# A change to a kernel

A Trainium2 kernel in raw Bass. Each change is traced through the code before it is run; then its result is given, and at the end why.

## The inputs

From the reference program:

~~~python
kernel_name = 'mk_macaron_d1_jaxref_r8_6b4119'
~~~

The reference program's inputs, by name, type and shape:

~~~text
L0_attn_x: float32 [4, 512, 128]
L0_attn_Wq: float32 [64, 64]
L0_attn_Wk: float32 [64, 64]
L0_attn_Wv: float32 [64, 64]
L0_attn_Wo: float32 [128, 64]
L0_attn_bo: float32 [128]
L0_ffn_Wq: float32 [128, 128]
L0_ffn_Wk_c: float32 [128, 32]
L0_ffn_Wv_c: float32 [128, 32]
L0_ffn_Wk: float32 [32, 128]
L0_ffn_Wv: float32 [32, 128]
L0_ffn_Wo: float32 [128, 128]
L0_ffn_W_shared_in: float32 [128, 512]
L0_ffn_W_shared_out: float32 [256, 128]
L0_ffn_W1_shared: float32 [128, 512]
L0_ffn_W2_experts: float32 [8, 256, 128]
L0_ffn_Wg_gate: float32 [128, 2]
L0_ffn_We_gate: float32 [128, 8]
L0_ffn_group_bias: float32 [2]
L0_ffn_expert_bias: float32 [8]
L0_ffn_norm1_w: float32 [128]
L0_ffn_norm2_w: float32 [128]
~~~

## The kernel

This version passes the check below. Parts that the changes do not touch are left out, as marked.

~~~python
from contextlib import ExitStack
import concourse.bass as bass
from concourse import mybir
import numpy as np
F32 = mybir.dt.float32
BF16 = mybir.dt.bfloat16
ALU = mybir.AluOpType
ACT = mybir.ActivationFunctionType
AX = mybir.AxisListType
B, S, C = 4, 512, 128
TT = S // 128
H = 16
HH = H // 2
G4 = H // 4
LAYERS = 3
UNITS = LAYERS * B
E_GRP, EPG = 2, 4
E = E_GRP * EPG
HID = 256
DC = 32
LN_EPS, RMS_EPS = 1e-5, 1e-6
PARTS = 3
COL = 32
VW = 9
ONE_COL = 8
AUG_RING = 3
MAX_RING, EXP_RING = 3, 2
TILES = H * TT
VECTOR_SPLITS = {0}
VECTOR_EXPERTS = {UNITS - 1}
P_RING = 2
def is_ffn(u):
    return u // B != 1
def ffn_index(u):
    return u if u < B else (B if u < 2 * B else u - B)
def before(u):
    return u - 1 if is_ffn(u - 1) else u - 1 - B
def head_dim(u):
    return C // H if is_ffn(u) else C // 2 // H
def product_rows(u):
    return head_dim(u) * PARTS * PARTS
def stack_dmas(u):
    return 2 * PARTS + 1 + (product_rows(u) < product_rows(0))
class Banks:
    def __init__(self):
        self.uses = [0] * (2 + MAX_RING + EXP_RING)
        self.order = list(range(len(self.uses)))
    def take(self, count, free):
        taken = []
        for _ in range(count):
            bank = next(i for i in self.order if i < free)
            self.order.remove(bank)
            self.order.append(bank)
            self.uses[bank] += 1
            taken.append((bank, self.uses[bank] - 1))
        return taken
PREP = {"norm_stats": [5], "norm_apply": [7], "x_transpose": [10], "qk_project": [14, 26], "qk_split": [19, 27],
        "v_project": [16], "stack": [26, 44]}
PREP_SECOND = {"norm_stats": [0], "norm_apply": [10], "x_transpose": [13], "qk_project": [13, 30],
               "qk_split": [26, 43], "v_project": [27], "stack": [28, 62]}
PREP_ATTN = {"norm_stats": [5], "norm_apply": [7], "x_transpose": [11], "qk_project": [14, 26], "qk_split": [22, 40],
             "v_project": [15], "stack": [26, 56]}
POST = {"heads_out": [1, 3, 4, 5], "heads_transpose": [7], "out_project": [9], "rms_stats": [13, 61],
# ... lines 64 to 66 left out
POST_ATTN = {"heads_out": [2, 2, 3, 3], "heads_transpose": [8], "out_project": [10], "attn_out": [12]}
POST_LAST_BUT_ONE = {"heads_out": [3, 3, 5, 5], "heads_transpose": [8], "out_project": [9], "rms_stats": [11, 61],
# ... lines 69 to 71 left out
POST_LAST = {"heads_out": [3, 3, 4, 4], "heads_transpose": [7], "out_project": [8], "rms_stats": [10],
             "rms_apply1": [10], "x1_transpose": [13], "logits": [15], "mlp_up": [14, 18, 23, 27],
             "router": [17, 18, 18, 24, 26, 26, 28, 30], "shared_out": [28],
             "expert": [36, 36, 37, 42, 43, 43, 48, 52]}
MAX_LATE = 15
ROWS_LATE = [5, 5]
WEIGH_LATE = 2
def prep_steps(u):
    at = PREP_SECOND if u == 1 else PREP if is_ffn(u) else PREP_ATTN
    steps = [(at[name][0], (name, u)) for name in ("norm_stats", "norm_apply", "x_transpose")]
    steps += [(at["qk_project"][0], ("qk_project", u, 0)), (at["qk_split"][0], ("qk_split", u, 0)),
              (at["v_project"][0], ("v_project", u)),
              (at["qk_project"][1], ("qk_project", u, 1)), (at["qk_split"][1], ("qk_split", u, 1))]
    return steps + [(at["stack"][qk], ("stack", u, qk)) for qk in range(2)]
def post_steps(u):
    at = POST_LAST if u == UNITS - 1 else POST_LAST_BUT_ONE if u == UNITS - 2 else POST if is_ffn(u) else POST_ATTN
    def several(name):
        return [(place, (name, u, i)) for i, place in enumerate(at[name])]
# ... lines 90 to 100 left out
ONE_BANK = {"x_transpose", "qk_project", "v_project", "heads_transpose", "out_project", "x1_transpose", "logits", "shared_out",
            "expert", "max_rows", "heads_out"}
TWO_BANKS = {"mlp_up"}
def plan():
    order = []
    first_place = -2 * TILES
    places = [[] for _ in range((UNITS + 5) * TILES)]
    def put(place, *step):
        places[place - first_place].append(step)
    for i in range(UNITS * TILES):
        put(i, "exp_scores", i // TILES, i % TILES // 4, i % 4)
    for u in range(UNITS):
        start = (u - 1) * TILES + MAX_LATE
        for m in range(TILES):
            put(start + m, "max_scores", u, m // TT, m % TT)
        for half in range(2):
            end = start + TILES // 2 * (half + 1) - 1
            put(end, "max_parts", u, half)
            put(end + ROWS_LATE[half], "max_rows", u, half)
        for s in range(TILES // 4):
            late = u * TILES + 4 * s + 3 + WEIGH_LATE
            put(late, "weigh_v", u, s)
            if s % TT == TT - 1:
                put(late, "heads_evacuate", u, s // TT)
    for t in range(-2, UNITS + 1):
        side = []
        if 0 <= t - 1:
            side += post_steps(t - 1)
        if t + 2 < UNITS:
            side += prep_steps(t + 2)
        for place, step in side:
            put(t * TILES + place, *step)
    banks = Banks()
    out = []
    max_end = (UNITS - 1) * TILES + MAX_LATE
    exp_end = UNITS * TILES
    for place, steps in enumerate(places, first_place):
        free = 2 + MAX_RING * (place >= max_end) + EXP_RING * (place >= exp_end)
        for step in steps:
            name, u = step[0], step[1]
            use = banks.take(2 if name in TWO_BANKS else 1 if name in ONE_BANK else 0, free)
            out.append((name, u, step[2:], use))
    return out
def macaron(nc, x, w, out):
    steps = plan()
    with ExitStack() as ctx:
        def sb(name, shape, dt=F32):
            return ctx.enter_context(nc.sbuf_tensor(name, shape, dt))
        def sem(name):
            return ctx.enter_context(nc.semaphore(name))
        X = sb("X", [128, B, TT, C])
# ... lines 152 to 158 left out
        q_aug = sb("q_aug", [128, AUG_RING, H, S], BF16)
        k_aug = sb("k_aug", [128, AUG_RING, H, S], BF16)
        v_aug = sb("v_aug", [128, AUG_RING, TT, H * VW])
        maxes = sb("maxes", [128, 2, 2, TT, HH])
        max_rest = sb("max_rest", [128, TT, HH])
        max_parts = sb("max_parts", [128, TT, PARTS, HH], BF16)
        maxT = sb("maxT", [PARTS * HH, S], BF16)
        probs = sb("probs", [128, P_RING, 4, S])
        heads = sb("heads", [128, G4, S])
        denom = sb("denom", [128, TT, H])
# ... lines 169 to 218 left out
        identb = sb("identb", [128, 128], BF16)
        power = sb("power", [128, TT])
        ones_row = sb("ones_row", [PARTS, 1, S], BF16)
        order0 = sb("order0", [128, TT, EPG])
        ps_max = ctx.enter_context(nc.psum_tensor("ps_max", [128, MAX_RING, S], F32))
        ps_exp = ctx.enter_context(nc.psum_tensor("ps_exp", [128, EXP_RING, S], F32))
        ps_out = ctx.enter_context(nc.psum_tensor("ps_out", [128, S], F32))
        ps = ctx.enter_context(nc.psum_tensor("ps", [128, 2, S], F32))
        scratch = nc.dram_tensor("qk_parts", [2, 2, PARTS, C // H, H, S], BF16, kind="Internal").ap()
        scratch_max = nc.dram_tensor("max_parts_rows", [2, PARTS, HH, S], BF16, kind="Internal").ap()
        early_loaded = sem("early_loaded")
        late_loaded = sem("late_loaded")
        x_loaded = sem("x_loaded")
        fused_done = sem("fused_done")
        fused_copied = sem("fused_copied")
        ones_set = sem("ones_set")
        aug_cleared = sem("aug_cleared")
        tables_loaded = sem("tables_loaded")
        identb_set = sem("identb_set")
        x0_loaded = sem("x0_loaded")
# ... lines 239 to 242 left out
        bank_full = [sem(f"bank_full{i}") for i in range(len(spare))]
        bank_free = [sem(f"bank_free{i}") for i in range(len(spare))]
        stats_done = sem("stats_done")
        rstd_done = sem("rstd_done")
# ... lines 247 to 249 left out
        aug_loaded = [sem(f"aug_loaded{i}") for i in range(AUG_RING)]
        max_full = sem("max_full")
        max_done = sem("max_done")
        max_split = sem("max_split")
        maxT_stored = sem("maxT_stored")
        max_loaded = [sem("max_loaded0"), sem("max_loaded1")]
        exp_full = sem("exp_full")
        exp_done = sem("exp_done")
        out_done = sem("out_done")
# ... lines 259 to 291 left out
        EARLY, LATE = 16 * len(early), 16 * len(late)
        scale = float(np.float32(1) / np.sqrt(np.float32(C // H)))
        uses = {(name, u, *args): use for name, u, args, use in steps}
        def pe_done(engine, *step):
            i, n = uses[step][-1]
            engine.wait_ge(bank_full[i], n + 1)
        def stacked(engine, u):
            engine.wait_ge(aug_loaded[u % AUG_RING], 16 * sum(stack_dmas(v) for v in range(u % AUG_RING, u + 1, AUG_RING)))
        def taken(engine, *step):
            for i, n in uses[step]:
                engine.wait_ge(bank_free[i], n + 1)
        block = ctx.enter_context(nc.Block())
        def experts_added(engine, u):
            if u in VECTOR_EXPERTS:
                for t in range(TT):
                    taken(engine, "expert", u, t, 1)
            else:
                engine.wait_ge(expert_added, TT * (ffn_index(u) + 1))
        def split(eng, seq, own_wait, u, qk):
            rows = H * head_dim(u)
            q = qf[0:rows, :]
            taken(eng, "qk_project", u, qk)
            if is_ffn(u):
                seq(eng.tensor_tensor(rope_s[:, :], rope_s[:, :], sinT[:, :], ALU.mult))
                own_wait()
                if u + qk:
                    eng.wait_ge(part_done, PARTS * (2 * u + qk))
                seq(eng.tensor_tensor(q, rope_c[:, :], rope_s[:, :], ALU.add))
                own_wait()
            if u:
                eng.wait_ge(parts_stored[qk], PARTS * 16 * u)
            h, m, l = (parts[0:rows, qk, c, :] for c in range(PARTS))
            n = PARTS * (2 * u + qk)
            eng.tensor_copy(h, q).then_inc(part_done, 1)
            eng.wait_ge(part_done, n + 1)
            seq(eng.tensor_tensor(rest[0:rows, :], q, h, ALU.subtract))
            own_wait()
            eng.tensor_copy(m, rest[0:rows, :]).then_inc(part_done, 1)
            eng.wait_ge(part_done, n + 2)
            eng.tensor_tensor(l, rest[0:rows, :], m, ALU.subtract).then_inc(part_done, 1)
        @block.sync
        def _(sp):
            sp.dma_start(X[:, 0, :, :], x[0].rearrange("(t p) c -> p t c", p=128)).then_inc(x0_loaded, 16)
            for to, of in early[1::2]:
                sp.dma_start(to, of).then_inc(early_loaded, 16)
            for to, of in ((cosT, w["cosT"]), (sinT, w["sinT"])):
                sp.dma_start(to[:, :], of).then_inc(tables_loaded, 16)
            for b in range(1, B):
                sp.dma_start(X[:, b, :, :], x[b].rearrange("(t p) c -> p t c", p=128)).then_inc(x_loaded, 16)
            for to, of in late:
                sp.dma_start(to, of).then_inc(late_loaded, 16)
            for name, u, args, use in steps:
                d, r, f = head_dim(u), u % AUG_RING, ffn_index(u)
                rows = H * d
                if name == "qk_split":
                    qk, = args
                    if u >= 2 and qk == 0:
                        stacked(sp, u - 2)
                    for c in range(PARTS):
                        sp.wait_ge(part_done, PARTS * (2 * u + qk) + c + 1)
                        sp.dma_start(scratch[u % 2, qk, c, 0:d, :, :].rearrange("d h n -> h d n"),
                                     parts[0:rows, qk, c, :]).then_inc(parts_stored[qk], 16)
                elif name == "stack":
                    qk, = args
                    sp.wait_ge(parts_stored[qk], PARTS * 16 * (u + 1))
                    if u < 2:
                        sp.wait_ge(aug_cleared, u + 1)
                    if u >= AUG_RING:
                        sp.wait_ge(exp_full, TILES * (u - AUG_RING + 1))
                    aug = (q_aug, k_aug)[qk]
                    v = scratch[u % 2, qk, :, 0:d, :, :]
                    for s in range(PARTS):
                        of = v if qk else v[s:s + 1].to_broadcast([PARTS, d, H, S])
                        sp.dma_start(aug[PARTS * d * s:PARTS * d * (s + 1), r, :, :], of).then_inc(aug_loaded[r], 16)
                    if qk:
                        p0 = product_rows(u)
                        sp.dma_start(k_aug[p0:p0 + PARTS, r, :, :], ones_row[:, :, :].to_broadcast([PARTS, H, S]))\
                            .then_inc(aug_loaded[r], 16)
                        if p0 < product_rows(0):
                            n = product_rows(0) - p0
                            sp.dma_start(k_aug[p0 + PARTS:p0 + PARTS + n, r, :, :],
                                         k_aug[128 - n:128, r, :, :]).then_inc(aug_loaded[r], 16)
                elif name == "max_rows":
                    half, = args
                    taken(sp, "max_rows", u, half)
                    if u:
                        sp.wait_ge(max_loaded[half], 16 * u)
                    sp.dma_start(scratch_max[half].rearrange("c h n -> (c h) n"), maxT[:, :]).then_inc(maxT_stored, 16)
                    sp.wait_ge(maxT_stored, 16 * (2 * u + half + 1))
                    p0 = product_rows(u)
                    sp.dma_start(q_aug[p0:p0 + PARTS, r, half * HH:(half + 1) * HH, :],
                                 scratch_max[half]).then_inc(max_loaded[half], 16)
                elif name == "unit_out" and u // B == LAYERS - 1:
                    b = u % B
                    sp.wait_ge(x_done, u + 1)
                    sp.dma_start(out[b].rearrange("(t p) c -> p t c", p=128), X[:, b, :, :]).then_inc(stored, 16)
                elif name == "finish":
                    t, = args
                    sp.wait_ge(finished, t + 1)
                    sp.dma_start(out[u % B, t * 128:(t + 1) * 128, :], X[:, u % B, t, :]).then_inc(stored, 16)
            sp.wait_ge(stored, 16 * (B - 1 + TT))
        @block.tensor
        def _(pe):
            def bank(use):
                i, n = use
                if n:
                    pe.wait_ge(bank_free[i], n)
                elif 2 <= i < 2 + MAX_RING:
                    pe.wait_ge(max_done, UNITS * TILES)
                elif i >= 2:
                    pe.wait_ge(exp_done, UNITS * TILES)
                return spare[i]
            pe.wait_ge(early_loaded, EARLY)
            for i in range(2):
                pe.matmul(ps_out[:, i * C:(i + 1) * C], kcT[:, i, :], kv2[:, i, :], start=True, stop=True).then_inc(fused_done, 1)
            for name, u, args, use in steps:
                d, r, b, f, ffn = head_dim(u), u % AUG_RING, u % B, ffn_index(u), is_ffn(u)
                rows = H * d
                if name == "x_transpose":
                    pe.wait_ge(src_done, u + 1)
                    o = bank(use[0])
                    for t in range(TT):
                        mm = pe.transpose(o[0:rows, t * 128:(t + 1) * 128], src[:, b, t, 0:rows], ident[:, :])
                    mm.then_inc(bank_full[use[0][0]], 1)
                elif name == "qk_project":
                    qk, = args
# ... lines 418 to 420 left out
                    pe.matmul(bank(use[0])[0:rows, :], (wq, wk)[qk][:, :] if ffn else awq[:, qk, :], xT[0:rows, :],
                              start=True, stop=True).then_inc(bank_full[use[0][0]], 1)
                elif name == "v_project":
                    taken(pe, "x_transpose", u)
                    o = bank(use[0])
                    wv_ = wv[:, :] if ffn else awq[:, 2, :]
                    for t in range(TT):
                        mm = pe.matmul(o[:, t * rows:(t + 1) * rows], xT[0:rows, t * 128:(t + 1) * 128], wv_,
                                       start=True, stop=True)
                    mm.then_inc(bank_full[use[0][0]], 1)
                elif name == "max_scores":
                    h, qt = args
                    n, k = u * TILES + h * TT + qt, product_rows(u)
                    if h == 0 and qt == 0:
                        stacked(pe, u)
                    if n >= MAX_RING:
                        pe.wait_ge(max_done, n - MAX_RING + 1)
                    pe.matmul(ps_max[:, n % MAX_RING, :], q_aug[0:k, r, h, qt * 128:(qt + 1) * 128],
                              k_aug[0:k, r, h, :], start=True, stop=True).then_inc(max_full, 1)
                elif name == "max_rows":
                    half, = args
                    pe.wait_ge(max_split, 2 * u + half + 1)
                    if u + half == 0:
                        pe.wait_ge(identb_set, 1)
                    o = bank(use[0]).bitcast(BF16)
                    for t in range(TT):
                        mm = pe.transpose(o[0:PARTS * HH, t * 128:(t + 1) * 128],
                                          max_parts[:, t, :, :].rearrange("p c h -> p (c h)"), identb[:, :])
                    mm.then_inc(bank_full[use[0][0]], 1)
                elif name == "exp_scores":
                    s, c = args
                    kt, h = s % TT, 4 * (s // TT) + c
                    n = u * TILES + 4 * s + c
                    if h % HH == 0 and kt == 0:
                        pe.wait_ge(max_loaded[h // HH], 16 * (u + 1))
                    if n >= EXP_RING:
                        pe.wait_ge(exp_done, n - EXP_RING + 1)
                    pe.matmul(ps_exp[:, n % EXP_RING, :], k_aug[:, r, h, kt * 128:(kt + 1) * 128],
                              q_aug[:, r, h, :], start=True, stop=True).then_inc(exp_full, 1)
                elif name == "weigh_v":
                    s, = args
                    g, kt, n = s // TT, s % TT, u * 16 + s
# ... lines 463 to 467 left out
                    for c in range(4):
                        h = 4 * g + c
                        mm = pe.matmul(ps_out[COL * c:COL * c + VW, :], v_aug[:, r, kt, h * VW:(h + 1) * VW],
                                       probs[:, n % P_RING, c, :], start=(kt == 0), stop=(kt == TT - 1))
                    mm.then_inc(out_done, 1)
                elif name == "heads_out":
                    t, = args
# ... lines 475 to 479 left out
                    for g in range(G4):
                        mm = pe.transpose(o[:, g * 128:(g + 1) * 128], heads[:, g, t * 128:(t + 1) * 128], ident[:, :])
                    mm.then_inc(bank_full[use[0][0]], 1)
                elif name == "heads_transpose":
                    taken(pe, "heads_out", u, TT - 1)
                    o = bank(use[0])
                    for t in range(TT):
                        mm = pe.transpose(o[0:rows, t * 128:(t + 1) * 128], attn[:, t, 0:rows], ident[:, :])
                    mm.then_inc(bank_full[use[0][0]], 1)
                elif name == "out_project":
                    taken(pe, "heads_transpose", u)
                    o = bank(use[0])
                    for t in range(TT):
                        mm = pe.matmul(o[:, t * C:(t + 1) * C], attnT[0:rows, t * 128:(t + 1) * 128],
                                       wo[:, :] if ffn else awo[:, :], start=True, stop=True)
                    mm.then_inc(bank_full[use[0][0]], 1)
                elif name == "x1_transpose":
                    pe.wait_ge(x1_done, f + 1)
                    o = bank(use[0])
                    for t in range(TT):
                        mm = pe.transpose(o[:, t * 128:(t + 1) * 128], src[:, b, t, :], ident[:, :])
                    mm.then_inc(bank_full[use[0][0]], 1)
                elif name == "logits":
                    taken(pe, "x1_transpose", u)
# ... lines 504 to 533 left out
        def _(dve):
            own = [0]
            def seq(ins):
                own[0] += 1
                ins.then_inc(dve_seq, 1)
            def own_wait():
                dve.wait_ge(dve_seq, own[0])
            def full(use):
                i, n = use
                dve.wait_ge(bank_full[i], n + 1)
                return spare[i]
            dve.wait_ge(x0_loaded, 16)
            for name, u, args, use in steps:
# ... lines 547 to 563 left out
                elif name == "norm_apply":
                    dve.wait_ge(rstd_done, u + 1)
                    own_wait()
                    dve.wait_ge(stats_done, u + 1)
# ... lines 568 to 577 left out
                elif name == "qk_project" and ffn:
                    qk, = args
                    if u + qk:
                        dve.wait_ge(part_done, PARTS * (2 * u + qk))
                    o = full(use[0])
                    if u + qk == 0:
# ... lines 584 to 588 left out
                elif name == "max_scores":
                    h, qt = args
                    n = u * TILES + h * TT + qt
                    if h == 0 and qt == 0 and u >= 2:
                        dve.wait_ge(max_split, 2 * (u - 1))
                    dve.wait_ge(max_full, n + 1)
                    dve.tensor_reduce(maxes[:, u % 2, h // HH, qt, h % HH:h % HH + 1], ps_max[:, n % MAX_RING, :],
                                      AX.X, ALU.max).then_inc(max_done, 1)
                elif name == "heads_out":
                    t, = args
# ... lines 599 to 631 left out
                elif name == "router":
# ... lines 633 to 636 left out
                    elif k == 4:
                        dve.wait_ge(router_act, f + 1)
                        dve.tensor_reduce(e_sum[:, :, :], ez[:, :, 0:EPG], AX.X, ALU.add).then_inc(router_dve, 1)
                    elif k == 6:
                        dve.wait_ge(router_pool, 4 * f + 3)
# ... lines 642 to 657 left out
                elif name == "expert":
# ... lines 659 to 673 left out
                    else:
# ... lines 675 to 677 left out
                        dve.tensor_tensor(prod[:, n % 2, half, :, :], o,
                                          gate[:, t, half * EPG:(half + 1) * EPG].unsqueeze(2)
                                          .to_broadcast([128, EPG, C]), ALU.mult).then_inc(bank_free[use[0][0]], 1)
                elif name == "rms_apply2":
                    dve.wait_ge(rms_done, 2 * f + 2)
# ... lines 683 to 688 left out
                elif name == "finish":
# ... lines 690 to 693 left out
                    own_wait()
                    dve.tensor_tensor(X[:, b, t, :], X[:, b, t, :], src[:, b, t, :], ALU.add).then_inc(finished, 1)
        @block.scalar
        def _(act):
            def full(use):
                i, n = use
                act.wait_ge(bank_full[i], n + 1)
                return spare[i]
            for to, of in early[0::2]:
                act.dma_start(to, of).then_inc(early_loaded, 16)
            act.wait_ge(early_loaded, EARLY)
            act.activation(identb[:, :], ident[:, :], ACT.Copy).then_inc(identb_set, 1)
            act.wait_ge(ones_set, 1)
            for name, u, args, use in steps:
# ... lines 708 to 714 left out
                elif name == "qk_project" and not ffn:
                    qk, = args
                    act.wait_ge(part_done, PARTS * (2 * u + qk))
                    ins = act.activation(qf[0:rows, :], full(use[0])[0:rows, :], ACT.Copy)
                    ins.then_inc(bank_free[use[0][0]], 1)
                elif name == "v_project":
                    if u >= AUG_RING:
                        act.wait_ge(out_done, 16 * (u - AUG_RING + 1))
                    to = v_aug[:, r, :, :].rearrange("p t (h e) -> p (t h) e", e=VW)[:, :, 0:d]
                    ins = act.activation(to, full(use[0])[:, 0:TT * rows].rearrange("p (m e) -> p m e", e=d), ACT.Copy)
                    ins.then_inc(bank_free[use[0][0]], 1)
                elif name == "max_rows":
                    half, = args
                    if u + half:
                        act.wait_ge(maxT_stored, 16 * (2 * u + half))
                    n = PARTS * HH
                    ins = act.activation(maxT[:, :], full(use[0]).bitcast(BF16)[0:n, 0:S], ACT.Copy)
                    ins.then_inc(bank_free[use[0][0]], 1)
                elif name == "exp_scores":
                    s, c = args
                    n, step = u * TILES + 4 * s + c, u * 16 + s
                    act.wait_ge(exp_full, n + 1)
                    if c == 0 and step >= P_RING:
                        act.wait_ge(out_done, step - P_RING + 1)
                    act.activation(probs[:, step % P_RING, c, :], ps_exp[:, n % EXP_RING, :], ACT.Exp,
                                   scale=scale).then_inc(exp_done, 1)
                elif name == "heads_evacuate":
                    g, = args
                    act.wait_ge(out_done, u * 16 + TT * (g + 1))
                    if u:
                        pe_done(act, "heads_out", u - 1, TT - 1)
                    act.activation(heads[:, g, :], ps_out[:, :], ACT.Copy).then_inc(heads_done, 1)
                elif name == "heads_transpose":
                    if u:
# ... lines 749 to 778 left out
                elif name == "mlp_up":
                    c, = args
                    if f:
                        pe_done(act, *(("shared_out", before(u)) if c < 2 else ("expert", before(u), TT - 1, 1)))
                    act.activation(hidden[:, c, :], full(use[0]), ACT.Tanh, scale=0.5).then_inc(tanh_done, 1)
        @block.gpsimd
        def _(pool):
            own = [0]
            def seq(ins):
                own[0] += 1
                ins.then_inc(pool_seq, 1)
                return ins
            def own_wait():
                pool.wait_ge(pool_seq, own[0])
# ... lines 793 to 802 left out
            for name, u, args, use in steps:
                d, r, b, f, ffn = head_dim(u), u % AUG_RING, u % B, ffn_index(u), is_ffn(u)
                rows = H * d
                if name == "norm_stats":
# ... lines 807 to 809 left out
                    if u:
                        pool.wait_ge(src_done, u)
                    pool.tensor_tensor(rstd[:, :], var_eps[:, :], power[:, :], ALU.pow).then_inc(rstd_done, 1)
                    if u < 2:
                        pool.wait_ge(rstd_done, u + 1)
                        if u == 0:
                            seq(pool.memset(k_aug[64:128, 0:1, :, :].bitcast(F32), 0.0))
                            own_wait()
                            pool.memset(q_aug[64:128, 0:1, :, :].bitcast(F32), 0.0).then_inc(aug_cleared, 1)
                            pool.wait_ge(aug_cleared, 1)
                            seq(pool.memset(k_aug[64:128, 1:, :, :].bitcast(F32), 0.0))
                            own_wait()
                        else:
                            pool.memset(q_aug[64:128, 1:, :, :].bitcast(F32), 0.0).then_inc(aug_cleared, 1)
                            pool.wait_ge(aug_cleared, 2)
                elif name == "qk_split" and u not in VECTOR_SPLITS:
                    split(pool, seq, own_wait, u, *args)
                elif name == "max_parts":
                    half, = args
                    pool.wait_ge(max_done, u * TILES + TILES // 2 * (half + 1))
                    if u + half:
                        pe_done(pool, "max_rows", *((u, 0) if half else (u - 1, 1)))
                    mx = maxes[:, u % 2, half, :, :]
                    h, m, l = (max_parts[:, :, c, :] for c in range(PARTS))
                    seq(pool.tensor_scalar(h, mx, -1.0, None, ALU.mult))
                    own_wait()
                    seq(pool.tensor_tensor(max_rest[:, :, :], mx, h, ALU.add))
                    own_wait()
                    seq(pool.tensor_scalar(m, max_rest[:, :, :], -1.0, None, ALU.mult))
                    own_wait()
                    seq(pool.tensor_tensor(max_rest[:, :, :], max_rest[:, :, :], m, ALU.add))
                    own_wait()
                    pool.tensor_scalar(l, max_rest[:, :, :], -1.0, None, ALU.mult).then_inc(max_split, 1)
                elif name == "rms_stats":
                    which, = args
                    pool.wait_ge(sums_done, 2 * f + which + 1)
# ... lines 846 to 850 left out
                elif name == "router":
                    k, = args
                    wide = [128, TT, EPG]
                    if k == 0:
# ... lines 855 to 867 left out
                        own_wait()
                        pool.tensor_tensor(e_in[:, :, :], e_in[:, :, :], e_tmp[:, :, :], ALU.add).then_inc(router_pool, 1)
                    elif k == 2:
                        pool.wait_ge(router_dve, 3 * f + 1)
# ... lines 872 to 942 left out
_PLAIN = ["ffn_Wq", "ffn_Wo", "ffn_Wk", "ffn_Wv", "ffn_W_shared_in", "ffn_W1_shared", "ffn_W_shared_out",
          "ffn_W2_experts", "ffn_Wg_gate", "ffn_We_gate", "ffn_group_bias", "ffn_expert_bias", "ffn_norm1_w",
          "ffn_norm2_w", "attn_bo"]
_TURNED = ["ffn_Wk_c", "ffn_Wv_c", "attn_Wq", "attn_Wk", "attn_Wv", "attn_Wo"]
def shape_constants():
    dh = C // H
    inv = (1.0 / np.power(np.float32(10000.0), np.arange(0, dh, 2, dtype=np.float32) / np.float32(dh))).astype(np.float32)
    ang = np.arange(S, dtype=np.float32)[:, None] * inv[None, :]
    rows = (np.arange(C) % dh) // 2
    sign = np.where(np.arange(C) % 2 == 0, np.float32(-1), np.float32(1))[:, None]
    out = {"cosT": np.cos(ang).T[rows], "sinT": sign * np.sin(ang).T[rows], "ident": np.eye(128)}
    out = {k: np.ascontiguousarray(v, dtype=np.float32) for k, v in out.items()}
    return out
def kernel(**inputs):
# ... lines 957 to 966 left out
    for name, a in arrays.items():
        feed[f"in_{name}_dram"] = a
        aps[name] = nc.dram_tensor(f"in_{name}_dram", a.shape, mybir.dt.from_np(a.dtype), kind="ExternalInput").ap()
    out = nc.dram_tensor("out_0_dram", (B, S, C), F32, kind="ExternalOutput").ap()
# ... lines 971 to 974 left out
~~~

## The check

Each version is built for the chip and then run in the instruction-level simulator with its race detector on. The run must end, and the outputs must be finite and agree with the reference within bounds. A version can fail by a data race, a semaphore race, a deadlock, NaN or inf, wrong values, a read of memory that it has not written, or a refusal by the build. The simulator fills memory that was never written with NaN and refuses most reads of bytes that still belong to an earlier tile.

## Change 1, to the kernel above

~~~diff
--- before.py
+++ after.py
@@ -29,6 +29,9 @@
 VECTOR_SPLITS = {0}
 VECTOR_EXPERTS = {UNITS - 1}
 P_RING = 2
+PIECES = 4
+STACK_DMAS = 1 + PARTS + 1
+EARLY_UNITS = {0, 1}
 def is_ffn(u):
     return u // B != 1
 def ffn_index(u):
@@ -39,8 +42,19 @@
     return C // H if is_ffn(u) else C // 2 // H
 def product_rows(u):
     return head_dim(u) * PARTS * PARTS
-def stack_dmas(u):
-    return 2 * PARTS + 1 + (product_rows(u) < product_rows(0))
+def stack_pieces(u):
+    return PIECES if u == 0 else 1
+def max_pieces(u):
+    return PIECES if u in EARLY_UNITS else 2
+def piece_heads(u, i):
+    n = H // max_pieces(u)
+    return i * n, n
+def piece_of(u, h):
+    return h // (H // max_pieces(u))
+def max_rows_before(u):
+    return sum(max_pieces(v) for v in range(u))
+def slot_uses(u, i):
+    return sum(i < max_pieces(v) for v in range(u))
 class Banks:
     def __init__(self):
         self.uses = [0] * (2 + MAX_RING + EXP_RING)
@@ -56,8 +70,10 @@
         return taken
 PREP = {"norm_stats": [5], "norm_apply": [7], "x_transpose": [10], "qk_project": [14, 26], "qk_split": [19, 27],
         "v_project": [16], "stack": [26, 44]}
-PREP_SECOND = {"norm_stats": [0], "norm_apply": [10], "x_transpose": [13], "qk_project": [13, 30],
-               "qk_split": [26, 43], "v_project": [27], "stack": [28, 62]}
+PREP_SECOND = {"norm_stats": [52], "norm_apply": [56], "x_transpose": [58], "qk_project": [61, 70],
+               "qk_split": [65, 74], "v_project": [66], "stack": [76, 86]}
+PREP_THIRD = {"norm_stats": [22], "norm_apply": [26], "x_transpose": [28], "qk_project": [31, 42],
+              "qk_split": [35, 46], "v_project": [36], "stack": [52, 62]}
 PREP_ATTN = {"norm_stats": [5], "norm_apply": [7], "x_transpose": [11], "qk_project": [14, 26], "qk_split": [22, 40],
              "v_project": [15], "stack": [26, 56]}
 POST = {"heads_out": [1, 3, 4, 5], "heads_transpose": [7], "out_project": [9], "rms_stats": [13, 61],
@@ -73,11 +89,11 @@
              "rms_apply1": [10], "x1_transpose": [13], "logits": [15], "mlp_up": [14, 18, 23, 27],
              "router": [17, 18, 18, 24, 26, 26, 28, 30], "shared_out": [28],
              "expert": [36, 36, 37, 42, 43, 43, 48, 52]}
-MAX_LATE = 15
-ROWS_LATE = [5, 5]
+MAX_LATE = [36, 36, 30, 25] + [20] * (UNITS - 3)
+ROWS_LATE = 5
 WEIGH_LATE = 2
 def prep_steps(u):
-    at = PREP_SECOND if u == 1 else PREP if is_ffn(u) else PREP_ATTN
+    at = PREP_SECOND if u == 1 else PREP_THIRD if u == 2 else PREP if is_ffn(u) else PREP_ATTN
     steps = [(at[name][0], (name, u)) for name in ("norm_stats", "norm_apply", "x_transpose")]
     steps += [(at["qk_project"][0], ("qk_project", u, 0)), (at["qk_split"][0], ("qk_split", u, 0)),
               (at["v_project"][0], ("v_project", u)),
@@ -101,6 +117,9 @@
 ONE_BANK = {"x_transpose", "qk_project", "v_project", "heads_transpose", "out_project", "x1_transpose", "logits", "shared_out",
             "expert", "max_rows", "heads_out"}
 TWO_BANKS = {"mlp_up"}
+def max_place(u, m):
+    start, end = ((v - 1) * TILES + MAX_LATE[v] for v in (u, u + 1))
+    return start + m * (end - start) // TILES
 def plan():
     order = []
     first_place = -2 * TILES
@@ -110,13 +129,12 @@
     for i in range(UNITS * TILES):
         put(i, "exp_scores", i // TILES, i % TILES // 4, i % 4)
     for u in range(UNITS):
-        start = (u - 1) * TILES + MAX_LATE
         for m in range(TILES):
-            put(start + m, "max_scores", u, m // TT, m % TT)
-        for half in range(2):
-            end = start + TILES // 2 * (half + 1) - 1
-            put(end, "max_parts", u, half)
-            put(end + ROWS_LATE[half], "max_rows", u, half)
+            put(max_place(u, m), "max_scores", u, m // TT, m % TT)
+        for i in range(max_pieces(u)):
+            end = max_place(u, TILES // max_pieces(u) * (i + 1) - 1)
+            put(end, "max_parts", u, i)
+            put(end + ROWS_LATE, "max_rows", u, i)
         for s in range(TILES // 4):
             late = u * TILES + 4 * s + 3 + WEIGH_LATE
             put(late, "weigh_v", u, s)
@@ -132,7 +150,7 @@
             put(t * TILES + place, *step)
     banks = Banks()
     out = []
-    max_end = (UNITS - 1) * TILES + MAX_LATE
+    max_end = max_place(UNITS - 1, TILES - 1) + 1
     exp_end = UNITS * TILES
     for place, steps in enumerate(places, first_place):
         free = 2 + MAX_RING * (place >= max_end) + EXP_RING * (place >= exp_end)
@@ -159,10 +177,10 @@
         q_aug = sb("q_aug", [128, AUG_RING, H, S], BF16)
         k_aug = sb("k_aug", [128, AUG_RING, H, S], BF16)
         v_aug = sb("v_aug", [128, AUG_RING, TT, H * VW])
-        maxes = sb("maxes", [128, 2, 2, TT, HH])
+        maxes = sb("maxes", [128, 2, TT, H])
         max_rest = sb("max_rest", [128, TT, HH])
-        max_parts = sb("max_parts", [128, TT, PARTS, HH], BF16)
-        maxT = sb("maxT", [PARTS * HH, S], BF16)
+        max_parts = sb("max_parts", [128, TT * PARTS * HH], BF16)
+        maxT = sb("maxT", [TT * PARTS * HH, 128], BF16)
         probs = sb("probs", [128, P_RING, 4, S])
         heads = sb("heads", [128, G4, S])
         denom = sb("denom", [128, TT, H])
@@ -224,15 +242,14 @@
         ps_exp = ctx.enter_context(nc.psum_tensor("ps_exp", [128, EXP_RING, S], F32))
         ps_out = ctx.enter_context(nc.psum_tensor("ps_out", [128, S], F32))
         ps = ctx.enter_context(nc.psum_tensor("ps", [128, 2, S], F32))
-        scratch = nc.dram_tensor("qk_parts", [2, 2, PARTS, C // H, H, S], BF16, kind="Internal").ap()
-        scratch_max = nc.dram_tensor("max_parts_rows", [2, PARTS, HH, S], BF16, kind="Internal").ap()
+        scratch = nc.dram_tensor("qk_parts", [2, 2, PARTS * C * S], BF16, kind="Internal").ap()
+        scratch_max = nc.dram_tensor("max_parts_rows", [PIECES, PARTS * HH * S], BF16, kind="Internal").ap()
         early_loaded = sem("early_loaded")
         late_loaded = sem("late_loaded")
         x_loaded = sem("x_loaded")
         fused_done = sem("fused_done")
         fused_copied = sem("fused_copied")
         ones_set = sem("ones_set")
-        aug_cleared = sem("aug_cleared")
         tables_loaded = sem("tables_loaded")
         identb_set = sem("identb_set")
         x0_loaded = sem("x0_loaded")
@@ -252,7 +269,8 @@
         max_done = sem("max_done")
         max_split = sem("max_split")
         maxT_stored = sem("maxT_stored")
-        max_loaded = [sem("max_loaded0"), sem("max_loaded1")]
+        first_loaded = [sem(f"first_loaded{i}") for i in range(PIECES)]
+        max_loaded = [sem(f"max_loaded{i}") for i in range(PIECES)]
         exp_full = sem("exp_full")
         exp_done = sem("exp_done")
         out_done = sem("out_done")
@@ -296,7 +314,18 @@
             i, n = uses[step][-1]
             engine.wait_ge(bank_full[i], n + 1)
         def stacked(engine, u):
-            engine.wait_ge(aug_loaded[u % AUG_RING], 16 * sum(stack_dmas(v) for v in range(u % AUG_RING, u + 1, AUG_RING)))
+            if u == 0:
+                for i in range(PIECES):
+                    engine.wait_ge(first_loaded[i], 16 * STACK_DMAS)
+            else:
+                n = sum(1 for v in range(u % AUG_RING, u + 1, AUG_RING) if v)
+                engine.wait_ge(aug_loaded[u % AUG_RING], 16 * STACK_DMAS * n)
+        def scratch_rows(u, qk):
+            d = head_dim(u)
+            v = scratch[u % 2, qk, 0:PARTS * H * d * S]
+            if qk:
+                return v.rearrange("(d c h n) -> d c h n", d=d, c=PARTS, h=H)
+            return v.rearrange("(c d h n) -> c d h n", d=d, c=PARTS, h=H)
         def taken(engine, *step):
             for i, n in uses[step]:
                 engine.wait_ge(bank_free[i], n + 1)
@@ -349,38 +378,43 @@
                         stacked(sp, u - 2)
                     for c in range(PARTS):
                         sp.wait_ge(part_done, PARTS * (2 * u + qk) + c + 1)
-                        sp.dma_start(scratch[u % 2, qk, c, 0:d, :, :].rearrange("d h n -> h d n"),
+                        to = scratch_rows(u, qk)[:, c, :, :] if qk else scratch_rows(u, qk)[c, :, :, :]
+                        sp.dma_start(to.rearrange("d h n -> h d n"),
                                      parts[0:rows, qk, c, :]).then_inc(parts_stored[qk], 16)
                 elif name == "stack":
                     qk, = args
                     sp.wait_ge(parts_stored[qk], PARTS * 16 * (u + 1))
-                    if u < 2:
-                        sp.wait_ge(aug_cleared, u + 1)
                     if u >= AUG_RING:
                         sp.wait_ge(exp_full, TILES * (u - AUG_RING + 1))
-                    aug = (q_aug, k_aug)[qk]
-                    v = scratch[u % 2, qk, :, 0:d, :, :]
-                    for s in range(PARTS):
-                        of = v if qk else v[s:s + 1].to_broadcast([PARTS, d, H, S])
-                        sp.dma_start(aug[PARTS * d * s:PARTS * d * (s + 1), r, :, :], of).then_inc(aug_loaded[r], 16)
-                    if qk:
-                        p0 = product_rows(u)
-                        sp.dma_start(k_aug[p0:p0 + PARTS, r, :, :], ones_row[:, :, :].to_broadcast([PARTS, H, S]))\
-                            .then_inc(aug_loaded[r], 16)
-                        if p0 < product_rows(0):
-                            n = product_rows(0) - p0
-                            sp.dma_start(k_aug[p0 + PARTS:p0 + PARTS + n, r, :, :],
-                                         k_aug[128 - n:128, r, :, :]).then_inc(aug_loaded[r], 16)
+                    p0, pieces = product_rows(u), stack_pieces(u)
+                    n = H // pieces
+                    for i in range(pieces):
+                        landed = aug_loaded[r] if u else first_loaded[i]
+                        heads_i = slice(i * n, (i + 1) * n)
+                        of = scratch_rows(u, qk)[:, :, heads_i, :]
+                        if qk == 0:
+                            of = of.rearrange("c d h n -> (c d) h n").unsqueeze(1)
+                            sp.dma_start(q_aug[0:p0, r, heads_i, :], of.to_broadcast([PARTS * d, PARTS, n, S]))\
+                              .then_inc(landed, 16)
+                        else:
+                            for s in range(PARTS):
+                                sp.dma_start(k_aug[PARTS * d * s:PARTS * d * (s + 1), r, heads_i, :],
+                                             of.rearrange("d c h n -> (d c) h n")).then_inc(landed, 16)
+                            sp.dma_start(k_aug[p0:p0 + PARTS, r, heads_i, :],
+                                         ones_row[:, :, :].to_broadcast([PARTS, n, S])).then_inc(landed, 16)
                 elif name == "max_rows":
-                    half, = args
-                    taken(sp, "max_rows", u, half)
-                    if u:
-                        sp.wait_ge(max_loaded[half], 16 * u)
-                    sp.dma_start(scratch_max[half].rearrange("c h n -> (c h) n"), maxT[:, :]).then_inc(maxT_stored, 16)
-                    sp.wait_ge(maxT_stored, 16 * (2 * u + half + 1))
+                    i, = args
+                    taken(sp, "max_rows", u, i)
+                    h0, n = piece_heads(u, i)
+                    rows_i = scratch_max[i, 0:PARTS * n * S]
+                    if slot_uses(u, i):
+                        sp.wait_ge(max_loaded[i], 16 * slot_uses(u, i))
+                    sp.dma_start(rows_i.rearrange("(c t q) -> t c q", t=TT, q=128), maxT[0:TT * PARTS * n, :])\
+                        .then_inc(maxT_stored, 16)
+                    sp.wait_ge(maxT_stored, 16 * (max_rows_before(u) + i + 1))
                     p0 = product_rows(u)
-                    sp.dma_start(q_aug[p0:p0 + PARTS, r, half * HH:(half + 1) * HH, :],
-                                 scratch_max[half]).then_inc(max_loaded[half], 16)
+                    sp.dma_start(q_aug[p0:p0 + PARTS, r, h0:h0 + n, :],
+                                 rows_i.rearrange("(c h n) -> c h n", h=n, n=S)).then_inc(max_loaded[i], 16)
                 elif name == "unit_out" and u // B == LAYERS - 1:
                     b = u % B
                     sp.wait_ge(x_done, u + 1)
@@ -431,32 +465,34 @@
                 elif name == "max_scores":
                     h, qt = args
                     n, k = u * TILES + h * TT + qt, product_rows(u)
-                    if h == 0 and qt == 0:
+                    if u == 0 and qt == 0 and h % (H // PIECES) == 0:
+                        pe.wait_ge(first_loaded[h // (H // PIECES)], 16 * STACK_DMAS)
+                    elif h == 0 and qt == 0:
                         stacked(pe, u)
                     if n >= MAX_RING:
                         pe.wait_ge(max_done, n - MAX_RING + 1)
                     pe.matmul(ps_max[:, n % MAX_RING, :], q_aug[0:k, r, h, qt * 128:(qt + 1) * 128],
                               k_aug[0:k, r, h, :], start=True, stop=True).then_inc(max_full, 1)
                 elif name == "max_rows":
-                    half, = args
-                    pe.wait_ge(max_split, 2 * u + half + 1)
-                    if u + half == 0:
+                    i, = args
+                    pe.wait_ge(max_split, max_rows_before(u) + i + 1)
+                    if u + i == 0:
                         pe.wait_ge(identb_set, 1)
-                    o = bank(use[0]).bitcast(BF16)
-                    for t in range(TT):
-                        mm = pe.transpose(o[0:PARTS * HH, t * 128:(t + 1) * 128],
-                                          max_parts[:, t, :, :].rearrange("p c h -> p (c h)"), identb[:, :])
-                    mm.then_inc(bank_full[use[0][0]], 1)
+                    n = TT * PARTS * piece_heads(u, i)[1]
+                    pe.transpose(bank(use[0]).bitcast(BF16)[0:n, 0:128], max_parts[:, 0:n], identb[:, :])\
+                      .then_inc(bank_full[use[0][0]], 1)
                 elif name == "exp_scores":
                     s, c = args
                     kt, h = s % TT, 4 * (s // TT) + c
                     n = u * TILES + 4 * s + c
-                    if h % HH == 0 and kt == 0:
-                        pe.wait_ge(max_loaded[h // HH], 16 * (u + 1))
+                    if h % (H // max_pieces(u)) == 0 and kt == 0:
+                        i = piece_of(u, h)
+                        pe.wait_ge(max_loaded[i], 16 * (slot_uses(u, i) + 1))
                     if n >= EXP_RING:
                         pe.wait_ge(exp_done, n - EXP_RING + 1)
-                    pe.matmul(ps_exp[:, n % EXP_RING, :], k_aug[:, r, h, kt * 128:(kt + 1) * 128],
-                              q_aug[:, r, h, :], start=True, stop=True).then_inc(exp_full, 1)
+                    k = product_rows(u) + PARTS
+                    pe.matmul(ps_exp[:, n % EXP_RING, :], k_aug[0:k, r, h, kt * 128:(kt + 1) * 128],
+                              q_aug[0:k, r, h, :], start=True, stop=True).then_inc(exp_full, 1)
                 elif name == "weigh_v":
                     s, = args
                     g, kt, n = s // TT, s % TT, u * 16 + s
@@ -590,9 +626,9 @@
                     h, qt = args
                     n = u * TILES + h * TT + qt
                     if h == 0 and qt == 0 and u >= 2:
-                        dve.wait_ge(max_split, 2 * (u - 1))
+                        dve.wait_ge(max_split, max_rows_before(u - 1))
                     dve.wait_ge(max_full, n + 1)
-                    dve.tensor_reduce(maxes[:, u % 2, h // HH, qt, h % HH:h % HH + 1], ps_max[:, n % MAX_RING, :],
+                    dve.tensor_reduce(maxes[:, u % 2, qt, h:h + 1], ps_max[:, n % MAX_RING, :],
                                       AX.X, ALU.max).then_inc(max_done, 1)
                 elif name == "heads_out":
                     t, = args
@@ -724,11 +760,11 @@
                     ins = act.activation(to, full(use[0])[:, 0:TT * rows].rearrange("p (m e) -> p m e", e=d), ACT.Copy)
                     ins.then_inc(bank_free[use[0][0]], 1)
                 elif name == "max_rows":
-                    half, = args
-                    if u + half:
-                        act.wait_ge(maxT_stored, 16 * (2 * u + half))
-                    n = PARTS * HH
-                    ins = act.activation(maxT[:, :], full(use[0]).bitcast(BF16)[0:n, 0:S], ACT.Copy)
+                    i, = args
+                    if u + i:
+                        act.wait_ge(maxT_stored, 16 * (max_rows_before(u) + i))
+                    n = TT * PARTS * piece_heads(u, i)[1]
+                    ins = act.activation(maxT[0:n, :], full(use[0]).bitcast(BF16)[0:n, 0:128], ACT.Copy)
                     ins.then_inc(bank_free[use[0][0]], 1)
                 elif name == "exp_scores":
                     s, c = args
@@ -810,36 +846,26 @@
                     if u:
                         pool.wait_ge(src_done, u)
                     pool.tensor_tensor(rstd[:, :], var_eps[:, :], power[:, :], ALU.pow).then_inc(rstd_done, 1)
-                    if u < 2:
-                        pool.wait_ge(rstd_done, u + 1)
-                        if u == 0:
-                            seq(pool.memset(k_aug[64:128, 0:1, :, :].bitcast(F32), 0.0))
-                            own_wait()
-                            pool.memset(q_aug[64:128, 0:1, :, :].bitcast(F32), 0.0).then_inc(aug_cleared, 1)
-                            pool.wait_ge(aug_cleared, 1)
-                            seq(pool.memset(k_aug[64:128, 1:, :, :].bitcast(F32), 0.0))
-                            own_wait()
-                        else:
-                            pool.memset(q_aug[64:128, 1:, :, :].bitcast(F32), 0.0).then_inc(aug_cleared, 1)
-                            pool.wait_ge(aug_cleared, 2)
                 elif name == "qk_split" and u not in VECTOR_SPLITS:
                     split(pool, seq, own_wait, u, *args)
                 elif name == "max_parts":
-                    half, = args
-                    pool.wait_ge(max_done, u * TILES + TILES // 2 * (half + 1))
-                    if u + half:
-                        pe_done(pool, "max_rows", *((u, 0) if half else (u - 1, 1)))
-                    mx = maxes[:, u % 2, half, :, :]
-                    h, m, l = (max_parts[:, :, c, :] for c in range(PARTS))
+                    i, = args
+                    pool.wait_ge(max_done, u * TILES + TILES // max_pieces(u) * (i + 1))
+                    if u + i:
+                        pe_done(pool, "max_rows", *((u, i - 1) if i else (u - 1, max_pieces(u - 1) - 1)))
+                    h0, n = piece_heads(u, i)
+                    mx, left = maxes[:, u % 2, :, h0:h0 + n], max_rest[:, :, 0:n]
+                    split_rows = max_parts[:, 0:TT * PARTS * n].rearrange("p (t c h) -> p t c h", t=TT, c=PARTS)
+                    h, m, l = (split_rows[:, :, c, :] for c in range(PARTS))
                     seq(pool.tensor_scalar(h, mx, -1.0, None, ALU.mult))
                     own_wait()
-                    seq(pool.tensor_tensor(max_rest[:, :, :], mx, h, ALU.add))
-                    own_wait()
-                    seq(pool.tensor_scalar(m, max_rest[:, :, :], -1.0, None, ALU.mult))
-                    own_wait()
-                    seq(pool.tensor_tensor(max_rest[:, :, :], max_rest[:, :, :], m, ALU.add))
-                    own_wait()
-                    pool.tensor_scalar(l, max_rest[:, :, :], -1.0, None, ALU.mult).then_inc(max_split, 1)
+                    seq(pool.tensor_tensor(left, mx, h, ALU.add))
+                    own_wait()
+                    seq(pool.tensor_scalar(m, left, -1.0, None, ALU.mult))
+                    own_wait()
+                    seq(pool.tensor_tensor(left, left, m, ALU.add))
+                    own_wait()
+                    pool.tensor_scalar(l, left, -1.0, None, ALU.mult).then_inc(max_split, 1)
                 elif name == "rms_stats":
                     which, = args
                     pool.wait_ge(sums_done, 2 * f + which + 1)
~~~

### Trace

1. Hunks, in order.
- Constants: `PIECES`, `STACK_DMAS` = 5, `EARLY_UNITS`.
- Helpers: `stack_pieces`, `max_pieces`, `piece_heads`, `piece_of`, `max_rows_before`, `slot_uses` replace `stack_dmas`.
- Schedule: `PREP_SECOND` moves later, `PREP_THIRD` is new, `MAX_LATE` becomes a list, and `max_place` sets places and `max_end`.
- Buffers: `maxes` [128,2,TT,H], `max_parts` [128,96], `maxT` [96,128], flat `scratch` and `scratch_max`.
- Semaphores: `aug_cleared` goes; `first_loaded[4]` and `max_loaded[4]` come.
- SP: `qk_split`, `stack` and `max_rows` are rewritten.
- PE: `max_scores` waits by piece, `max_rows` is one transpose, and `exp_scores` contracts k rows instead of 128.
- DVE, ACT, Pool: piece indices; the augmentation memsets are removed.

2. Can `max_place` index past the list? `MAX_LATE` has 4 + 9 = 13 entries and the largest index is `UNITS` = 12. Unit 11 gives start 660, end 724, last tile 723, so `max_end` is 724. In range.

3. Does every row load precede its exponent in plan order?
- Unit 0: scores occupy -28..35. The pieces end at -13, 3, 19, 35 and their rows come at -8, 8, 24, 40. Exponents of the four head groups start at 0, 16, 32, 48.
- Unit 1: start 36, span 58. Pieces end at 49, 64, 78, 93; rows 54, 69, 83, 98; exponents 64, 80, 96, 112.
- Unit 2: start 94, span 59. Halves end at 122, 152; rows 127, 157; exponents 128, 160.
- Unit 3: halves end at 181, 211; rows 186, 216; exponents 192, 224.
- Unit 4 on: rows at +56 and +88 of (u-1)·64, exponents at +64 and +96.
The tightest is 127 against 128, and it still precedes.

4. Does every stack precede its scores? Unit 0's stacks are at -102 and -84, scores from -28. Unit 1's are at 12 and 22, scores from 36. Unit 2's are at 52 and 62, scores from 94. Unit 3's are at 90 and 108, scores from 153. An attention unit's are at +26 and +56 of (u-2)·64, scores at +84. Unit 3 waits `exp_full` for 64, issued by place 63. No wait here points at a later step.

5. Does the Pool order close a cycle early? Pool has `max_parts`(0,0) at -13, `qk_split`(1,0) at 1, `max_parts`(0,1) at 3, `qk_split`(1,1) at 10. DVE's `qk_project`(1,1) at 6 waits `part_done` for 9, which the split at 1 supplies. `max_parts`(0,1) needs `max_done` 32, whose last tile is at place 3 and is put before it. The scores of a unit are put first, then its parts, so a shared place keeps the right order.

6. Do the load counts agree? For u = 0 each piece gets one q DMA, three k DMAs and one ones DMA: 5, or 80 on `first_loaded[i]`. PE waits 80 at heads 0, 4, 8, 12. Other units get 5 DMAs on `aug_loaded[r]`; `stacked` counts slot users other than unit 0, so unit 3 waits 80 and unit 6 waits 160. Could unit u+3's increments meet unit u's wait? They follow `exp_full` of all of unit u, hence PE's wait; SP's own wait is earlier on its queue. Only the full total meets each wait; the Trainium skill's DMA page warns that DMAs in flight on one semaphore can fill a partial count.

7. Is the q/k arithmetic right? In `q_aug` the row is (c·d + dd)·3 + rep. In `k_aug` it is 3·d·s + 3·dd + c. Equal rows pair q part s with k part c at the same dd: nine products. With d = 8 that is 72 rows, with d = 4 it is 36. The source `(c d)` has strides d·H·S and H·S, and `(d c)` has 3·H·S and H·S, so both merge even on a head slice. The q destination [72,n,512] and source [24,3,n,512] hold equal counts; the older code also paired a three-dim destination with a four-dim source. The flat scratch needs 3·128·512 at most, exactly its size.

8. With the memsets gone, is an unwritten row read? Exponents read `0:k`, k = `p0 + PARTS`, 75 or 39. q rows 0:p0 come from the stack and p0:p0+3 from `max_rows`; k rows 0:p0 come from three DMAs and the last three from `ones_row`. Scores read `0:p0` only. Every contracted row is written, and a stale row above k is not read.

9. `aug_cleared` also ordered SP after Pool. Who now orders the `ones_row` write before the DMA at stack(0,1)? SP waits `parts_stored` for 48, fed by DMAs that waited `part_done`, which DVE raises after PE's projection, after `src_done`, after Pool's `rstd_done`. ACT also has `act.wait_ge(ones_set, 1)` before its loop. The instruction writing `ones_row` is in left-out lines, so whether its completion is tied to that chain cannot be read; the printed chain shows no missing edge if Pool writes it ahead of its loop.

10. Is the maximum transpose laid out right? `max_parts` columns are (t c h), n = 48 or 96, so the transpose gives [n,128] with row t·(3·heads) + ch. SP stores `(c t q) -> t c q`, where c absorbs part and head: address ch·512 + t·128 + q. The readback `(c h n)` with n = 512 recovers part, head, position. `maxT` has 96 rows, enough. The Trainium skill's PSUM page warns that a 2-byte transpose writes in pairs; 128 unit-step columns are even and aligned, so each lands at its address.

11. Do buffer reuses hold?
- `max_parts`: Pool waits `pe_done` of the previous piece, the first of unit 2 on (1, 3).
- `maxT`: ACT waits `maxT_stored` 16·(before + i); SP waits one more after storing.
- `scratch_max[i]`: SP waits `max_loaded[i]` 16·`slot_uses`; for unit 2, i = 1 that is 32. PE waits 48 there.
- `maxes`: DVE waits `max_split` for `max_rows_before(u-1)`, 4 at unit 2 and 8 at unit 3, the units up to u-2.
- `scratch`: `stacked(sp, u-2)` precedes writes to that parity.
Can the next `max_loaded` increment meet PE's older wait? Piece 0's next rows need PE's transpose at 64u+56, after the exponent at 64u. Each closes.

12. Do Pool's removed waits leave a hazard? The removed `rstd_done` wait preceded only the memsets; the next `rstd` write still has `pool.wait_ge(src_done, u)`. The removed `seq` calls lower `own[0]` and the increments alike.

13. Do operands and space fit? `max_parts` stays at 192 bytes, `maxT` falls from 1024 to 256, `maxes` is unchanged. Pool touches only SBUF. K of 75 or 39 starts at partition 0. The semaphore list grows by five on balance.

14. No printed line gives a fault. The riskiest access is the `ones_row` DMA without `aug_cleared`, ordered by the `part_done` chain as far as it is printed; next is the narrowed exponent read, closed by `k = product_rows(u) + PARTS`. Left-out waits on `xT`, `rope` and loading under the moved unit 1 and 2 places are the rest of the risk. The forecast is a pass.

Verdict before the run: it passes the check (chance of passing: 80 in 100).

### Result

The version passed the check.

## Why change 1 passed

A near version deadlocked:

~~~text
DeadlockException: Deadlock detected!
simulate(): machine quiescent with 34 timeline(s) still parked — deadlock:
  core 0 I-11262: parked on SemWait { wait: SyncWait { sync_type: semaphore, id: 119, ant_name: Some("bank_free1"), wait_mode: sem_ge_imm, wait_value: Some(16), wait_reg: None }, receive_overhead_ns: 35 }
  core 0 I-1145: parked on SemWait { wait: SyncWait { sync_type: semaphore, id: 135, ant_name: Some("max_done"), wait_mode: sem_ge_imm, wait_value: Some(126), wait_reg: None }, receive_overhead_ns: 29 }
[cut]
~~~

From that version to this one:

~~~diff
--- before.py
+++ after.py
@@ -90,5 +90,5 @@
              "router": [17, 18, 18, 24, 26, 26, 28, 30], "shared_out": [28],
              "expert": [36, 36, 37, 42, 43, 43, 48, 52]}
-MAX_LATE = [36, 36] + [20] * (UNITS - 2)
+MAX_LATE = [36, 36, 30, 25] + [20] * (UNITS - 3)
 ROWS_LATE = 5
 WEIGH_LATE = 2
@@ -118,4 +118,7 @@
             "expert", "max_rows", "heads_out"}
 TWO_BANKS = {"mlp_up"}
+def max_place(u, m):
+    start, end = ((v - 1) * TILES + MAX_LATE[v] for v in (u, u + 1))
+    return start + m * (end - start) // TILES
 def plan():
     order = []
@@ -127,9 +130,8 @@
         put(i, "exp_scores", i // TILES, i % TILES // 4, i % 4)
     for u in range(UNITS):
-        start = (u - 1) * TILES + MAX_LATE[u]
         for m in range(TILES):
-            put(start + m, "max_scores", u, m // TT, m % TT)
+            put(max_place(u, m), "max_scores", u, m // TT, m % TT)
         for i in range(max_pieces(u)):
-            end = start + TILES // max_pieces(u) * (i + 1) - 1
+            end = max_place(u, TILES // max_pieces(u) * (i + 1) - 1)
             put(end, "max_parts", u, i)
             put(end + ROWS_LATE, "max_rows", u, i)
@@ -149,5 +151,5 @@
     banks = Banks()
     out = []
-    max_end = (UNITS - 1) * TILES + MAX_LATE[UNITS - 1]
+    max_end = max_place(UNITS - 1, TILES - 1) + 1
     exp_end = UNITS * TILES
     for place, steps in enumerate(places, first_place):
~~~

The schedule could most easily have broken where unit 1's scores meet unit 2's. PE issues in plan order and tile n first waits `pe.wait_ge(max_done, n - MAX_RING + 1)`, so every tile up to n - 3 must already stand earlier in PE's stream.

With `[36, 36] + [20] * (UNITS - 2)` the near version placed unit 1's tiles at 36..99 and unit 2's from 84. At place 84 PE issues unit 1's tile 48 (n = 112), then meets unit 2's tile 0 (n = 128), which waits for 128 - 3 + 1 = 126. Only 113 tiles are issued by then, and the rest of unit 1 stands behind the wait. The message shows `max_done` with `wait_value: Some(126)`, which fits exactly. The `bank_free1` wait is likely a consequence; the message names no pair.

Here `max_place` runs each unit from its own start to the next unit's: `start + m * (end - start) // TILES`. Since m is below 64, the last place is below `end`. Unit 1 takes 36..93, unit 2 94..152, unit 3 153..211, so n rises monotonically along PE's stream. The rule, that a counted wait must not precede in one in-order stream the instructions that feed it, comes from the code and the message.

The trace in hindsight. The forecast was right, but the decisive `max_done` ring order was never tested. Step 3 prints correct ranges (-28..35, 36 to 93, 94 to 152) that show no overlap, yet uses them only for row loads against exponents; step 2 checks only the index range.

One false step. Step 11: "PE's transpose at 64u+56" holds only from u = 3; for u = 0, 1, 2 the next unit's first rows come at 54, 127 and 186. All still follow the exponent at 64u, so its conclusion stands.

Step 9 rested on left-out lines about `ones_row`. The pass settles that doubt and the moved unit 1 and 2 places for the simulator only; a chip run was not run.

To carry over. When a schedule shifts start places per unit, check that tile numbers stay monotone in the engine's stream wherever a ring wait counts them, by comparing each unit's last place with the next unit's first.
